# Two-layer graph attention with residual products and layer normalisation

A Trainium2 kernel in Tile, and a series of changes to it. Each change is traced through the code, then its result is given.

Nodes are sorted by in-degree into `NT` tiles of 128, and `slots` lists for each tile the table rows that its nodes attend to. Each layer gathers those rows by indirect DMA from the GpSimd queue into a ring of 28 or 40 row buffers, takes a softmax of the logits with ScalarE and VectorE, and sums the weighted rows partly by diagonal matmuls into PSUM and partly on VectorE. Layer 1 scatters its projected rows to `table2` and stores its transposed output in `h1_d`; layer 2 adds a residual product, normalises and scatters to `out`. Dense products and residuals share the two slots of tag `big` in `ps_big`. Dependencies tracked per buffer and the release of tile slots order the engines.

## The inputs

The reference program's inputs, by name, type and shape:

~~~text
x: float32 [10000, 768]
src: int32 [170000]
dst: int32 [170000]
L0_gnn_W1: float32 [768, 1024]
L0_gnn_a_src1: float32 [4, 256]
L0_gnn_a_dst1: float32 [4, 256]
L0_gnn_b1: float32 [1024]
L0_gnn_g1: float32 [1024]
L0_gnn_be1: float32 [1024]
L0_gnn_Wr1: float32 [768, 1024]
L0_gnn_br1: float32 [1024]
L0_gnn_W2: float32 [1024, 768]
L0_gnn_a_src2: float32 [1, 768]
L0_gnn_a_dst2: float32 [1, 768]
L0_gnn_b2: float32 [768]
L0_gnn_g2: float32 [768]
L0_gnn_be2: float32 [768]
L0_gnn_Wr2: float32 [1024, 768]
L0_gnn_br2: float32 [768]
~~~

## The kernel

This version passes the check below. Parts that the changes do not touch are left out, as marked.

~~~python
import itertools
import math
from contextlib import ExitStack, contextmanager
import concourse.bass as bass
import concourse.tile as tile
from concourse import mybir
from concourse._compat import with_exitstack
from concourse.bass import ds
from concourse.masks import make_identity
F32 = mybir.dt.float32
I32 = mybir.dt.int32
AF = mybir.ActivationFunctionType
OP = mybir.AluOpType
AX = mybir.AxisListType
P = 128
BANK = 512
BIG = 1.0e30
SLOPE = 0.2
EPS = 1e-5
NO_NODE = 1 << 20
DEGREES = 64
LISTS = 4
G = 4
RING1 = 28
RING2 = 40
LEAD = 3
ON_PE1 = 2
ON_PE = 3
def chunk_counts(n_edges):
    used = n_edges // P + 1
    return used, -(-used // P) * P + G
def slot_counts(n_nodes, n_edges):
    rate = max(n_edges / n_nodes - 1.0, 0.1)
    tails, term, below = [], math.exp(-rate), 0.0
    for k in range(DEGREES):
        below += term
        tails.append(max(n_nodes * (1.0 - below), 0.0))
        term *= rate / (k + 1)
    counts = []
    for t in range(-(-n_nodes // P)):
        room = t * P if t else 0.002
        k = next((k for k, m in enumerate(tails)
                  if m + 4.0 * math.sqrt(m * (1.0 - m / n_nodes)) * (t > 0) <= room), DEGREES - 3)
        counts.append(min(k + 1, DEGREES - 2))
    return counts
@with_exitstack
def gnn_kernel(ctx, tc, x, x_cols, src, dst, src_col, dst_col, W1, a_src1, a_dst1, b1, g1, be1, Wr1, br1,
               W2, a_src2, a_dst2, b2, g2, be2, Wr2, br2, out, n_edges):
    nc = tc.nc
    N, D0 = out.shape
    H1, DH1 = a_src1.shape
    H2, DH2 = a_src2.shape
    C1, C2 = H1 * DH1, H2 * DH2
    R1, R2 = C1 + 2 * H1, C2 + 2 * H2
    NT = -(-N // P)
    NP = NT * P
    NCH = src_col.shape[1]
    NA = dst.shape[0] // (P * P)
    CAPS = slot_counts(N, n_edges)
    SLOTS = [c + 1 for c in CAPS]
    FIRST = [sum(SLOTS[t + 1:]) for t in range(NT)]
    TOTAL = FIRST[0] + SLOTS[0]
    PSUM = bass.MemoryType.PSUM
    K0, K1 = D0 // P, C1 // P
    dram = ctx.enter_context(tc.tile_pool(name="dram", bufs=1, space=bass.MemoryType.DRAM))
    table1 = dram.tile([NP + 1, R1], F32, name="table1")
    table2 = dram.tile([NP + 1, R2], F32, name="table2")
    res2 = dram.tile([NP, C2], F32, name="res2")
    h1_d = dram.tile([NT, P, C1], F32, name="h1_d")
    shift = dram.tile([1, C2], F32, name="shift")
    order_d = [dram.tile([NP, 4], I32, name=f"order{i}_d") for i in range(LISTS)]
    consts = ctx.enter_context(tc.tile_pool(name="consts", bufs=1))
    ps_big = ctx.enter_context(tc.tile_pool(name="ps_big", bufs=2, space=PSUM))
    ps_tr = None
    @contextmanager
    def psum_for_transposes():
        nonlocal ps_tr
        with tc.tile_pool(name="ps_tr", bufs=2, space=PSUM) as ps_tr:
            yield
    ident = consts.tile([P, P], F32, name="ident")
    make_identity(nc, ident)
    node = consts.tile([P, P], F32, name="node")
    nc.gpsimd.iota(node, pattern=[[1, P]], base=0, channel_multiplier=0,
                   allow_small_or_imprecise_dtypes=True)
    eps = consts.tile([P, 1], F32, name="eps")
    nc.vector.memset(eps, EPS)
    slots = consts.tile([P, TOTAL], I32, name="slots")
    order = consts.tile([P, NT], I32, name="order")
    fits = consts.tile([1, 1], I32, name="fits")
    lift = consts.tile([P, 1], F32, name="lift")
    def spread(pool, v, name):
        n = v.shape[-1] if len(v.shape) == 1 else v.shape[0] * v.shape[1]
        b = pool.tile([P, n], F32, name=name)
        nc.scalar.dma_start(b, bass.AP(tensor=v.tensor, offset=v.offset, ap=[[0, P], [1, n]]))
        return b
    def weights(pool, w, name, more=0):
        k, n = w.shape
        s = pool.tile([P, k // P, n + more], F32, name=name)
        nc.sync.dma_start(s[:, :, :n], w.rearrange("(k p) n -> p k n", p=P))
        return s
    def transposed(pool, a, n, name):
        k = n // P
        aT = pool.tile([P, k, P], F32, name=name)
        for j in range(0, k, BANK // P):
            m = min(BANK // P, k - j)
            p = ps_tr.tile([P, BANK // P, P], F32, name="tr")
            for i in range(m):
                nc.tensor.transpose(p[:, i, :], a[:, (j + i) * P:(j + i + 1) * P], ident)
            nc.scalar.copy(aT[:, j:j + m, :], p[:, :m, :])
        return aT
    def product(aT, w, n):
        k = w.shape[1]
        p = ps_big.tile([P, 2 * BANK], F32, name="big")
        for c in range(0, n, BANK):
            e = min(n, c + BANK)
            for j in range(k):
                nc.tensor.matmul(p[:, c:e], aT[:, j, :], w[:, j, c:e], start=(j == 0), stop=(j == k - 1))
        return p
    def inverse_deviation(pool, a, n):
        k = -(-n // BANK)
        st = pool.tile([P, k, 6], F32, name="st")
        for j in range(k):
            nc.vector.bn_stats(st[:, j, :], a[:, j * (n // k):(j + 1) * (n // k)])
        mv = pool.tile([P, 2], F32, name="mv")
        nc.vector.bn_aggr(mv, st.rearrange("p k s -> p (k s)"))
        sd = pool.tile([P, 1], F32, name="sd")
        nc.scalar.activation(sd, mv[:, 1:2], AF.Sqrt, bias=eps)
        nc.vector.reciprocal(sd, sd)
        return mv[:, 0:1], sd
    def leaky(to, a):
        nc.vector.scalar_tensor_tensor(to, a, SLOPE, a, op0=OP.mult, op1=OP.max)
    def prepare():
        with tc.tile_pool(name="prep", bufs=1, side="right") as pool, \
                tc.tile_pool(name="prep2", bufs=2, side="right") as pool2:
            rows = pool.tile([P, NA, P], I32, name="rows")
            nc.sync.dma_start(rows, bass.AP(tensor=dst.tensor, offset=0, ap=[[P, P], [P * P, NA], [1, P]]))
            nxt = pool.tile([P, NA, P], I32, name="nxt")
            nc.sync.dma_start(nxt, bass.AP(tensor=dst.tensor, offset=1, ap=[[P, P], [P * P, NA], [1, P]]))
            info = pool.tile([P, NT, 4], I32, name="info")
# ... lines 140 to 142 left out
            fall = pool2.tile([P, NA * P], F32, name="less", bufs=1).rearrange("p (a e) -> p a e", e=P)
            nc.vector.tensor_tensor(fall, rows, nxt, op=OP.subtract)
            wrong = pool.tile([P, 3], F32, name="wrong")
            nc.vector.reduce_max(wrong[:, 0:1], fall.rearrange("p a e -> p (a e)"), axis=AX.X)
            last = pool.tile([P, NA], F32, name="last")
            nc.vector.tensor_copy(last, rows[:, :, P - 1])
            most = pool.tile([P, NA, P], F32, name="most")
            for a in range(NA):
                p = ps_tr.tile([P, BANK // P, P], F32, name="tr")
                nc.tensor.transpose(p[:, 0, :], last[:, a:a + 1].to_broadcast([P, P]), ident)
                nc.vector.tensor_copy(most[:, a, :], p[:, 0, :])
            NB = NT + 1
            ids = pool.tile([P, NB], F32, name="ids")
            nc.gpsimd.iota(ids, pattern=[[1, NB]], base=0, channel_multiplier=NT,
                           allow_small_or_imprecise_dtypes=True)
            whole = pool.tile([P, NB], F32, name="whole")
            rest = pool.tile([P, NB], F32, name="rest")
            at = pool.tile([P, NB], I32, name="at")
            W, STEP = 8, 3
            yield
            def remainder(j, m, chunk):
                below = pool2.tile([P, STEP, P], F32, name="below", bufs=1)
                nc.vector.tensor_tensor(below[:, :m], chunk[:, :m],
                                        ids[:, j:j + m, None].to_broadcast([P, m, P]), op=OP.is_lt)
                nc.vector.reduce_sum(rest[:, j:j + m], below[:, :m], axis=AX.X)
            asked = []
            for j in range(0, NB, STEP):
                m = min(STEP, NB - j)
                for i in range(j, j + m):
                    less = pool2.tile([P, NA * P], F32, name="less", bufs=1)
# ... lines 173 to 175 left out
                chunk = pool2.tile([P, STEP, P], I32, name="chunk")
# ... lines 177 to 186 left out
            first = pool.tile([P, NB], F32, name="first")
            nc.vector.scalar_tensor_tensor(first, whole, float(P), rest, op0=OP.mult, op1=OP.add)
            count = pool.tile([P, NT], F32, name="count")
# ... lines 190 to 192 left out
            D = DEGREES
            real = pool.tile([P, NT], F32, name="real")
            nc.vector.tensor_scalar(real, ids[:, :NT], float(N), None, op0=OP.is_lt)
            key = pool.tile([P, NT], F32, name="key")
            nc.vector.scalar_tensor_tensor(key, count, 1.0, real, op0=OP.add, op1=OP.mult)
            nc.vector.tensor_scalar(key, key, 0.0, float(D - 1), op0=OP.max, op1=OP.min)
            hot = pool.tile([P, NT, D], F32, name="hot")
            nc.vector.tensor_tensor(hot, key[:, :, None].to_broadcast([P, NT, D]),
                                    node[:, None, :D].to_broadcast([P, NT, D]), op=OP.is_equal)
            before = pool.tile([P, NT + 1, D], F32, name="before")
# ... lines 203 to 207 left out
            ones = pool.tile([P, P], F32, name="ones")
            nc.vector.memset(ones, 1.0)
            number = pool.tile([P, 1], F32, name="number")
            nc.gpsimd.iota(number, pattern=[[0, 1]], base=0, channel_multiplier=1,
                           allow_small_or_imprecise_dtypes=True)
            lower = pool.tile([P, P], F32, name="lower")
            nc.vector.tensor_scalar(lower, node, number, None, op0=OP.is_gt)
            yield
            p = ps_tr.tile([P, BANK // P, P], F32, name="tr")
            nc.tensor.matmul(p[:, 0, :D], ones, before[:, NT, :], start=True, stop=True)
            each = pool.tile([P, D], F32, name="each")
# ... lines 219 to 221 left out
            while s < D:
                more = pool.tile([P, D], F32, name=f"more{s}")
# ... lines 224 to 227 left out
            rank = pool.tile([P, NT], F32, name="rank")
            for j in range(0, NT, W):
                m = min(W, NT - j)
                p = ps_tr.tile([P, BANK // P, P], F32, name="tr").rearrange("p a b -> p (a b)")
                nc.tensor.matmul(p[:, :m * D], lower, hot[:, j:j + m, :], start=True, stop=False)
                nc.tensor.matmul(p[:, :m * D], ones, before[:, j:j + m, :], start=False, stop=True)
                place = pool2.tile([P, W, D], F32, name="place", bufs=1)
# ... lines 235 to 240 left out
            to = pool.tile([P, NT], I32, name="to")
            nc.vector.tensor_copy(to, rank)
            facts = pool.tile([P, NT, 4], I32, name="facts")
# ... lines 244 to 254 left out
            sorted_ = pool.tile([P, NT, 4], I32, name="sorted_")
            others = [pool.tile([P, NT, 4], I32, name=n) for n in ("rows", "nxt", "info")]
# ... lines 257 to 264 left out
            begin = pool.tile([P, NT], I32, name="begin")
            nc.vector.tensor_copy(begin, sorted_[:, :, 1])
            filled = pool.tile([P, NT], F32, name="filled")
            nc.vector.tensor_copy(filled, sorted_[:, :, 2])
            room = pool.tile([P, NT], F32, name="room")
# ... lines 270 to 276 left out
            worst = pool.tile([P, 1], F32, name="worst")
            nc.vector.reduce_max(worst, wrong, axis=AX.X)
            yield
            p = ps_tr.tile([P, BANK // P, P], F32, name="tr")
# ... lines 281 to 283 left out
            def listed(t, window):
                k = CAPS[t]
                have = pool2.tile([P, CAPS[0]], F32, name="have")
                nc.vector.tensor_scalar(have[:, :k], node[:, :k], filled[:, t:t + 1], None, op0=OP.is_lt)
                got = pool2.tile([P, CAPS[0]], F32, name="got")
                nc.vector.tensor_scalar(got[:, :k], window[:, :k], float(-NP), None, op0=OP.add)
                nc.vector.tensor_mul(got[:, :k], got[:, :k], have[:, :k])
                nc.vector.tensor_scalar_add(slots[:, FIRST[t] + 1:FIRST[t] + 1 + k], got[:, :k], float(NP))
                nc.vector.tensor_copy(slots[:, FIRST[t]:FIRST[t] + 1], order[:, t:t + 1])
            asked = []
            for t in range(NT):
                k = CAPS[t]
                window = pool2.tile([P, CAPS[0]], I32, name="window", bufs=10)
# ... lines 297 to 306 left out
            for r in asked:
                listed(*r)
    def gather(to, table, index, **more):
        nc.gpsimd.indirect_dma_start(out=to, out_offset=None, in_=table,
                                     in_offset=bass.IndirectOffsetOnAxis(ap=index, axis=0), **more)
    def divided(small, h_, acc, total, bias, heads, dh):
        inv = small.tile([P, heads], F32, name="inv")
        nc.vector.tensor_scalar(inv, total, 1e-16, None, op0=OP.add)
        nc.vector.reciprocal(inv, inv)
        for h in range(heads):
            s = slice(h * dh, (h + 1) * dh)
            if bias is None:
                nc.vector.tensor_scalar(h_[:, s], acc[:, s], inv[:, h:h + 1], None, op0=OP.mult)
            else:
                nc.vector.scalar_tensor_tensor(h_[:, s], acc[:, s], inv[:, h:h + 1], bias[:, s],
                                               op0=OP.mult, op1=OP.add)
    class Ring:
        def __init__(self, pool, table, row, size):
            self.table, self.size, self.issued = table, size, 0
            self.rows = pool.tile([P, size, row], F32, name="ring")
        def fetch(self, upto):
            for q in range(self.issued, min(upto, TOTAL)):
                gather(self.slot(q), self.table[:, :], slots[:, q:q + 1])
                self.issued = q + 1
        def slot(self, q):
            return self.rows[:, q % self.size, :]
        def parts(self, lo, hi):
            while lo < hi:
                r = lo % self.size
                m = min(hi - lo, self.size - r)
                yield lo, lo + m, self.rows[:, r:r + m, :]
                lo += m
    def logits(small, ring, lo, hi, ad, heads, c, top=None):
        n = hi - lo
        e = small.tile([P, ring.size, heads], F32, name="e")[:, :n]
# ... lines 342 to 345 left out
        new = small.tile([P, heads], F32, name="new")
        nc.vector.reduce_max(new, e.rearrange("p k h -> p h k"), axis=AX.X)
        if top is not None:
            nc.vector.tensor_max(new, new, top)
        nc.vector.tensor_tensor(e, e, new[:, None, :].to_broadcast([P, n, heads]), op=OP.subtract)
        nc.scalar.activation(e, e, AF.Exp)
        return e, new
    def normalised(small, e, heads):
        total = small.tile([P, heads], F32, name="total")
        nc.vector.reduce_sum(total, e.rearrange("p k h -> p h k"), axis=AX.X)
        nc.vector.tensor_scalar(total, total, 1e-16, None, op0=OP.add)
        nc.vector.reciprocal(total, total)
        nc.vector.tensor_mul(e, e, total[:, None, :].to_broadcast([P, e.shape[1], heads]))
    def weigh(acc, row, e, dh, first=None, shared=False):
        if shared:
            for h in range(e.shape[1]):
                s = slice(h * dh, (h + 1) * dh)
                nc.scalar.activation(row[:, s], row[:, s], AF.Copy, scale=e[:, h:h + 1])
            c = e.shape[1] * dh
            nc.vector.tensor_add(acc[:, :c], acc[:, :c], row[:, :c])
            return
        for h in range(e.shape[1]):
            s = slice(h * dh, (h + 1) * dh)
            nc.vector.scalar_tensor_tensor(acc[:, s], row[:, s], e[:, h:h + 1],
                                           (acc if first is None else first)[:, s], op0=OP.mult, op1=OP.add)
    def attend_parts(small, ring, acc, h_, ad, bias, heads, dh, t):
        c = heads * dh
        groups = -(-SLOTS[t] * 2 // ring.size)
        cuts = [FIRST[t] + SLOTS[t] * g // groups for g in range(groups + 1)]
        top = total = None
        nc.vector.memset(acc[:, :c], 0.0)
        for lo, hi in zip(cuts, cuts[1:]):
            e, new = logits(small, ring, lo, hi, ad, heads, c, top)
            part = small.tile([P, heads], F32, name="part")
            nc.vector.reduce_sum(part, e.rearrange("p k h -> p h k"), axis=AX.X)
            if top is not None:
                fade = small.tile([P, heads], F32, name="fade")
# ... lines 383 to 394 left out
    def deviation(small, a, n):
        k = -(-n // BANK)
        st = small.tile([P, k, 6], F32, name="st")
        for j in range(k):
            nc.vector.bn_stats(st[:, j, :], a[:, j * (n // k):(j + 1) * (n // k)])
        mv = small.tile([P, 2], F32, name="mv")
        nc.vector.bn_aggr(mv, st.rearrange("p k s -> p (k s)"))
        sd = small.tile([P, 1], F32, name="sd")
        nc.scalar.activation(sd, mv[:, 1:2], AF.Sqrt, bias=eps)
        return mv[:, 0:1], sd
    def scaled(to, a, n, mean_and_deviation, g, b):
        mean, inv = mean_and_deviation
        nc.vector.scalar_tensor_tensor(to, a[:, :n], mean, g, op0=OP.subtract, op1=OP.mult)
        nc.vector.reciprocal(inv, inv)
        nc.vector.scalar_tensor_tensor(to, to, inv, b, op0=OP.mult, op1=OP.add)
    def columns(to, a):
        p = ps_big.tile([P, 2 * BANK], F32, name="big").rearrange("p (k n) -> p k n", n=P)
        for i in range(to.shape[1]):
            nc.tensor.transpose(p[:, i, :], a[:, i * P:(i + 1) * P], ident)
        def move(j, e):
            return lambda: nc.scalar.copy(to[:, j:e, :], p[:, j:e, :])
        return [move(j, min(j + BANK // P, to.shape[1])) for j in range(0, to.shape[1], BANK // P)]
    def load(s, w):
        nc.sync.dma_start(s[:, :, :w.shape[1]], w.rearrange("(k p) n -> p k n", p=P))
    def spread_br1(pool, name):
        b = pool.tile([P, K1], F32, name="br1_c")
        with nc.allow_non_contiguous_dma(reason="1024 numbers"):
            nc.scalar.dma_start(b, br1.rearrange("(k p) -> p k", p=P))
        to = pool.tile([P, K1, P], F32, name=name)
        nc.vector.tensor_copy(to, b[:, :, None].to_broadcast([P, K1, P]))
        return to
    wp = ctx.enter_context(tc.tile_pool(name="wp", bufs=1, side="right"))
    w2, wr1 = (wp.tile([P, k, n], F32, name=s) for s, k, n in (("w2", K1, R2), ("wr1", K0, C1)))
    with tc.tile_pool(name="w1", bufs=1) as w1p, tc.tile_pool(name="l1", bufs=2) as io, \
            psum_for_transposes(), tc.manual_schedule():
        w1 = w1p.tile([P, K0, C1], F32, name="w1")
        xTs = {}
        def load_x(t):
            if t < NT:
                xTs[t] = io.tile([P, K0, P], F32, name="xT", bufs=3)
                nc.sync.dma_start(xTs[t], x_cols[t])
# ... lines 436 to 440 left out
        none = w1p.tile([P, R1], F32, name="none")[:1]
# ... lines 442 to 445 left out
        b1_b = w1p.tile([P, R1], F32, name="none")[:, :C1]
        nc.scalar.dma_start(b1_b, bass.AP(tensor=b1.tensor, offset=b1.offset, ap=[[0, P], [1, C1]]))
        def weight_steps():
# ... lines 449 to 452 left out
            for i, a in enumerate((a_src2, a_dst2)):
                vec = spread(w1p, a, "a2")
                for k in range(K1):
                    yield
                    m = io.tile([P, C1], F32, name="scr")[:, :C2]
# ... lines 458 to 462 left out
            row = io.tile([P, R1], F32, name="row")
            nc.scalar.copy(row[:, :R2], q[:, :R2])
            nc.vector.tensor_add(lift, row[:, C2:C2 + 1], row[:, C2 + 1:R2])
            nc.scalar.dma_start(shift, row[0:1, :C2])
        steps = itertools.zip_longest(prepare(), weight_steps())
        for t in range(NT):
            p = product(xTs.pop(t), w1, C1)
            row = io.tile([P, R1], F32, name="row")
            nc.scalar.copy(row[:, :C1], p[:, :C1])
            for i, vec in enumerate((as_b, ad_b)):
                m = io.tile([P, C1], F32, name="scr")
                nc.vector.tensor_mul(m, p[:, :C1], vec)
                for h in range(H1):
                    s = slice(h * DH1, (h + 1) * DH1)
                    nc.scalar.activation(m[:, s], m[:, s], AF.Copy,
                                         accum_out=row[:, C1 + i * H1 + h:C1 + i * H1 + h + 1])
            nc.gpsimd.tensor_add(row[:, :C1], row[:, :C1], b1_b)
            load_x(t + 2)
            nc.sync.dma_start(table1[t * P:(t + 1) * P, :], row)
            next(steps, None)
        for _ in steps:
            pass
    SLOTS, FIRST = SLOTS[::-1], FIRST[::-1]
    def nodes(t):
        return order[:, NT - 1 - t:NT - t]
    def ordered_layer1():
        with tc.tile_pool(name="b1", bufs=1) as pool, tc.tile_pool(name="small1", bufs=2) as small, \
                tc.tile_pool(name="ps_acc1", bufs=2, space=PSUM) as ps_acc, tc.manual_schedule():
            ring = Ring(pool, table1, R1, RING1)
            ring.fetch(SLOTS[0])
            def fetch_x(t):
                xt = pool.tile([P, D0], F32, name="xt", bufs=2)
                gather(xt, x[:, :], nodes(t))
                return xt
            xs = {t: fetch_x(t) for t in range(min(2, NT))}
            ring.fetch(RING1)
            g1_b, be1_b = (spread(pool, v, n) for v, n in ((g1, "g1"), (be1, "be1")))
            def transposed_x(t):
                to = pool.tile([P, K0, P], F32, name="xT", bufs=2)
                return to, columns(to, xs[t])
            def weights_of(t):
                n = SLOTS[t]
                e, _ = logits(small, ring, FIRST[t], FIRST[t] + n, ring.slot(FIRST[t])[:, C1 + H1:], H1, C1)
                yield e
                normalised(small, e, H1)
                acc = ps_acc.tile([P, 2 * BANK], F32, name="acc")
                diagonals = pool.tile([P, ON_PE1 * H1, P], F32, name="diagonals")
                for k in range(ON_PE1):
                    for i in range(H1):
                        nc.scalar.activation(diagonals[:, k * H1 + i, :], ident, AF.Copy, scale=e[:, k, i:i + 1])
                for k in range(ON_PE1):
                    for i in range(H1):
                        c, d = i * DH1, (i + 1) * DH1
                        nc.tensor.matmul(acc[:, c:d], diagonals[:, k * H1 + i, :],
                                         ring.slot(FIRST[t] + k)[:, c:d],
                                         start=(k == 0 and c % BANK == 0),
                                         stop=(k == ON_PE1 - 1 and (d % BANK == 0 or d == C1)),
                                         skip_group_check=True)
                yield acc
# ... lines 522 to 524 left out
            for t in range(NT + 1):
# ... lines 526 to 530 left out
                if last:
# ... lines 532 to 534 left out
                    hT = pool.tile([P, K1, P], F32, name="hT")
# ... lines 536 to 539 left out
                def dense():
                    nonlocal last, row, q
                    if last:
                        nc.sync.dma_start(h1_d[t - 1], hT.rearrange("p k n -> p (k n)"))
                        q = product(hT, w2, R2)
                        row = pool.tile([P, R2], F32, name="row")
                    last = [None, product(xT, wr1, C1), None] if live else None
                def next_x():
                    nonlocal xT, moves
                    if row is not None:
                        nc.scalar.copy(row, q[:, :R2])
                    if t + 1 < NT:
                        xT, moves = transposed_x(t + 1)
                events += [(ON_PE1 + 3, dense), (n * 3 // 4, next_x)]
                def due(k):
                    while events and events[0][0] <= k:
                        events.pop(0)[1]()
                if live:
                    h_ = pool.tile([P, C1], F32, name="h")
                    if whole:
                        e, acc = ready
                    else:
                        due(ON_PE1 + 3)
                        acc = ps_acc.tile([P, 2 * BANK], F32, name="acc")
                        ad = small.tile([P, H1], F32, name="ad")
                        nc.vector.tensor_copy(ad, ring.slot(FIRST[t])[:, C1 + H1:])
                        attend_parts(small, ring, acc, h_, ad, None, H1, DH1, t)
                    ready = []
                    ahead = iter(())
                    if whole and t + 1 < NT and SLOTS[t + 1] + LEAD <= ring.size:
                        ahead = weights_of(t + 1)
                    for k in range(n if whole else 0):
                        if k >= n - LEAD:
                            ready += itertools.islice(ahead, 1)
                        if k >= ON_PE1:
                            weigh(acc, ring.slot(FIRST[t] + k), e[:, k], DH1, shared=(k - ON_PE1) % 3)
                        ring.fetch(FIRST[t] + k + 1 + ring.size)
                        due(k)
                due(DEGREES)
                if row is not None:
                    nc.gpsimd.indirect_dma_start(
                        out=table2[:, :], out_offset=bass.IndirectOffsetOnAxis(ap=nodes(t - 1), axis=0),
                        in_=row, in_offset=None)
                if live:
                    last[0], last[2] = h_, acc if whole else h_
                    if t + 2 < NT:
                        xs[t + 2] = fetch_x(t + 2)
    def ordered_layer2():
        with tc.tile_pool(name="b2", bufs=1) as pool, tc.tile_pool(name="small2", bufs=2) as small, \
                tc.tile_pool(name="ps_acc2", bufs=2, space=PSUM) as ps_acc, tc.manual_schedule():
            ring = Ring(pool, table2, R2, RING2)
            ring.fetch(SLOTS[0])
            wr2, parts = w2[:, :, :C2], [wr1[:, k, :] for k in range(K0)]
            load(wr2, Wr2)
            b2_b, g2_b, be2_b = (spread(pool, v, n) for v, n in ((b2, "b2"), (g2, "g2"), (be2, "be2")))
            more = pool.tile([P, C2], F32, name="out")
            nc.scalar.dma_start(more, bass.AP(tensor=br2.tensor, offset=br2.offset, ap=[[0, P], [1, C2]]))
            nc.vector.tensor_add(be2_b, be2_b, more)
            brT = spread_br1(pool, "brT")
            more = pool.tile([P, C2], F32, name="out")
            nc.scalar.dma_start(more, shift.to_broadcast([P, C2]))
            nc.vector.tensor_add(b2_b, b2_b, more)
            def fetch_x(t):
                hT, xt = parts[t % 2], parts[2 + t % 2][:, :D0]
                nc.sync.dma_start(hT, h1_d[t])
                gather(xt, x[:, :], nodes(t))
                return hT.rearrange("p (k n) -> p k n", n=P), xt
            ones = pool.tile([1, P], F32, name="ones")
            nc.vector.memset(ones, 1.0)
            def weights_of(t):
                n = SLOTS[t]
                ad = small.tile([P, H2], F32, name="ad")
                nc.vector.tensor_add(ad, ring.slot(FIRST[t])[:, C2 + H2:], lift)
                e, _ = logits(small, ring, FIRST[t], FIRST[t] + n, ad, H2, C2)
                yield e
                normalised(small, e, H2)
                acc = ps_acc.tile([P, 2 * BANK], F32, name="acc")
                diagonals = pool.tile([P, ON_PE, P], F32, name="diagonals")
                for k in range(ON_PE):
                    nc.scalar.activation(diagonals[:, k, :], ident, AF.Copy, scale=e[:, k, :])
                for c in range(0, C2, BANK):
                    d = min(C2, c + BANK)
                    nc.tensor.matmul(acc[:, c:d], ones, b2_b[0:1, c:d], start=True, stop=False)
                for k in range(ON_PE):
                    for c in range(0, C2, BANK):
                        d = min(C2, c + BANK)
                        nc.tensor.matmul(acc[:, c:d], diagonals[:, k, :], ring.slot(FIRST[t] + k)[:, c:d],
                                         start=False, stop=(k == ON_PE - 1))
                yield acc
            def residual(t):
                hT, xt = fetch_x(t)
                r = ps_big.tile([P, 2 * BANK], F32, name="big")
                for c in range(0, C2, BANK):
                    d = min(C2, c + BANK)
                    nc.tensor.matmul(r[:, c:d], ident, xt[:, c:d], start=True, stop=False)
                    for j in range(K1):
                        nc.tensor.matmul(r[:, c:d], hT[:, j, :], wr2[:, j, c:d], start=False,
                                         stop=(j == K1 - 1))
                return r
            rs = {0: residual(0)}
            q = product(brT, wr2, C2)
            ring.fetch(RING2)
            last = None
            ready = []
            assert SLOTS[0] <= ring.size
            for t in range(NT + 1):
                live = t < NT
                n = SLOTS[t] if live else 0
                whole = live and n <= ring.size
                if whole and not ready:
                    ready = list(weights_of(t))
                if last:
                    h, r, mean_rows = last
                    scaled(h, mean_rows, C2, deviation(small, mean_rows, C2), g2_b, be2_b)
                    nc.vector.tensor_add(h, h, r[:, :C2])
                    mean, inv = deviation(small, h, C2)
                    o = pool.tile([P, C2], F32, name="out")
                def finish():
                    nc.vector.reciprocal(inv, inv)
                    less = small.tile([P, 1], F32, name="less")
                    nc.vector.scalar_tensor_tensor(less, mean, -1.0, inv, op0=OP.mult, op1=OP.mult)
                    nc.scalar.activation(o, h, AF.Identity, bias=less, scale=inv)
                if live:
                    r = rs.pop(t)
# ... lines 664 to 666 left out
                    else:
                        if last:
                            finish()
                        acc = ps_acc.tile([P, 2 * BANK], F32, name="acc")
                        ad = small.tile([P, H2], F32, name="ad")
                        nc.vector.tensor_add(ad, ring.slot(FIRST[t])[:, C2 + H2:], lift)
                        attend_parts(small, ring, acc, h_, ad, b2_b, H2, DH2, t)
                    ready = []
                    ahead = iter(())
                    if whole and t + 1 < NT and SLOTS[t + 1] + LEAD <= ring.size:
                        ahead = weights_of(t + 1)
                    for k in range(n if whole else 0):
                        if k >= n - LEAD:
                            ready += itertools.islice(ahead, 1)
                        if k >= ON_PE:
                            weigh(acc, ring.slot(FIRST[t] + k), e[:, k], DH2)
                        ring.fetch(FIRST[t] + k + 1 + ring.size)
                        if last and k == ON_PE + 1:
                            finish()
                        if not t and k == n - LEAD:
                            nc.vector.tensor_add(be2_b, be2_b, q[:, :C2])
                        if t + 1 < NT and not k:
                            rs[t + 1] = residual(t + 1)
                    if t + 1 < NT and t + 1 not in rs:
                        rs[t + 1] = residual(t + 1)
                elif last:
                    finish()
                if last:
                    nc.gpsimd.indirect_dma_start(
                        out=out, out_offset=bass.IndirectOffsetOnAxis(ap=nodes(t - 1), axis=0),
                        in_=o, in_offset=None, bounds_check=N - 1, oob_is_err=False)
                last = (h_, r, acc if whole else h_) if live else None
    def general_path():
        def scaled_norm(small, a, n, g, b):
            mean, inv = inverse_deviation(small, a, n)
            nc.vector.scalar_tensor_tensor(a, a, mean, g, op0=OP.subtract, op1=OP.mult)
            nc.vector.scalar_tensor_tensor(a, a, inv, b, op0=OP.mult, op1=OP.add)
        def plain_norm(small, a, n):
            mean, inv = inverse_deviation(small, a, n)
            nc.vector.tensor_scalar(a, a, mean, inv, op0=OP.subtract, op1=OP.mult)
        def after_layer1(work, small, acc, total, xt, wr1, w2, wr2, vec):
            b1_b, g1_b, be1_b, br1_b = vec
            h = work.tile([P, C1], F32, name="h")
            r = product(transposed(work, xt, D0, "xT"), wr1, C1)
            rb = work.tile([P, C1], F32, name="rb")
            nc.vector.tensor_add(rb, r[:, :C1], br1_b)
# ... lines 713 to 715 left out
            hT = transposed(work, h, C1, "hT")
            q = product(hT, w2, R2)
            row = work.tile([P, R2], F32, name="row")
            nc.scalar.copy(row, q[:, :R2])
# ... lines 720 to 722 left out
        def after_layer2(keep, small, acc, total, r2, vec):
            b2_b, g2_b, be2_b = vec
            h = keep.tile([P, C2], F32, name="h")
            divided(small, h, acc, total, b2_b, H2, DH2)
            scaled_norm(small, h, C2, g2_b, be2_b)
            nc.vector.tensor_add(h, h, r2)
            plain_norm(small, h, C2)
            return h
        def layer2_vectors(pool):
            b2_b, g2_b, be2_b, br2_b = (spread(pool, v, n) for v, n in
                                        ((b2, "b2"), (g2, "g2"), (be2, "be2"), (br2, "br2")))
            nc.vector.tensor_add(be2_b, be2_b, br2_b)
            return b2_b, g2_b, be2_b
        def rows_of(t):
            return min(P, N - t * P)
        def find_bounds(bounds):
            with tc.tile_pool(name="find", bufs=1) as pool:
                rows = pool.tile([P, NA, P], I32, name="rows")
                nc.sync.dma_start(rows, bass.AP(tensor=dst.tensor, offset=0,
                                                ap=[[P, P], [P * P, NA], [1, P]]))
                ends = pool.tile([P, 2, NA], F32, name="ends")
                nc.vector.tensor_reduce(ends[:, 0], rows, axis=AX.X, op=OP.min)
                nc.vector.tensor_reduce(ends[:, 1], rows, axis=AX.X, op=OP.max)
                least, most = (pool.tile([P, NA, P], F32, name=n) for n in ("least", "most"))
                for i, to in enumerate((least, most)):
                    for a in range(NA):
                        p = ps_tr.tile([P, BANK // P, P], F32, name="tr")
                        nc.tensor.transpose(p[:, 0, :], ends[:, i, a:a + 1].to_broadcast([P, P]), ident)
                        nc.vector.tensor_copy(to[:, a, :], p[:, 0, :])
                span = pool.tile([P, 2], F32, name="span")
# ... lines 753 to 755 left out
                hit = pool.tile([P, NA * P], F32, name="hit")
# ... lines 757 to 760 left out
                at = pool.tile([P, NA * P], F32, name="at")
                got = pool.tile([P, 2], F32, name="got")
# ... lines 763 to 770 left out
        def attend_chunks(keep, work, small, lists, table, row, heads, dh, t):
# ... lines 772 to 774 left out
            acc = keep.tile([P, row], F32, name="gacc")
            nc.sync.dma_start(acc, table[t * P:(t + 1) * P, :])
            top = keep.tile([P, heads], F32, name="top")
            nc.vector.tensor_copy(top, acc[:, c:c + heads])
            total = keep.tile([P, heads], F32, name="total")
            nc.vector.memset(total, 1.0)
            adm = keep.tile([P, 2 * heads], F32, name="adm")
            nc.vector.tensor_copy(adm[:, :heads], acc[:, c + heads:])
            tmp = small.tile([P, heads], F32, name="tmp")
# ... lines 784 to 789 left out
            with tc.For_i(lo, hi, G) as i:
                idx = small.tile([P, G], I32, name="idx")
                nc.vector.tensor_copy(idx, srcs[:, ds(i, G)])
                own = small.tile([P, G], F32, name="own")
                nc.vector.tensor_scalar(own, dsts[:, ds(i, G)], float(-t * P), None, op0=OP.add)
                xg = work.tile([P, G, row], F32, name="gx")
                for g in range(G):
                    gather(xg[:, g, :], table[:, :], idx[:, g:g + 1])
                hot = work.tile([P, G, P], F32, name="ghot")
                nc.vector.tensor_tensor(hot, node[:, None, :].to_broadcast([P, G, P]),
                                        own[:, :, None].to_broadcast([P, G, P]), op=OP.is_equal)
                off = work.tile([P, G, P], F32, name="off")
                nc.gpsimd.tensor_scalar(off, hot, BIG, -BIG, op0=OP.mult, op1=OP.add)
                hotT = work.tile([P, G, P], F32, name="hotT")
                ph = ps_tr.tile([P, BANK // P, P], F32, name="tr")
# ... lines 805 to 807 left out
                tops = small.tile([P, G, heads], F32, name="tops")
                for g in range(0, G, zg):
                    z = work.tile([P, zg, heads, P], F32, name="z")
# ... lines 811 to 813 left out
                    pz = ps_tr.tile([P, BANK // P, P], F32, name="tr")
# ... lines 815 to 818 left out
                best = small.tile([P, heads], F32, name="best")
                nc.vector.reduce_max(best, tops.rearrange("p g h -> p h g"), axis=AX.X)
                nc.vector.tensor_max(top, top, best)
                tmp = small.tile([P, heads], F32, name="tmp")
                nc.vector.tensor_add(tmp, top, adm[:, :heads])
                new = small.tile([P, heads], F32, name="gnew")
                leaky(new, tmp)
                fade = small.tile([P, heads], F32, name="gfade")
# ... lines 827 to 829 left out
                sel = ps_tr.tile([P, BANK // P, P], F32, name="tr").rearrange("p a b -> p (a b)")
# ... lines 831 to 833 left out
                e = small.tile([P, G, heads], F32, name="ge")
# ... lines 835 to 839 left out
                tot = ps_tr.tile([P, BANK // P, P], F32, name="tr")[:, 0, :heads]
                agg = ps_big.tile([P, 2 * BANK], F32, name="big")
                for g in range(G):
                    nc.tensor.matmul(tot, hot[:, g, :], e[:, g, :], start=(g == 0), stop=(g == G - 1))
                for g in range(G):
                    wt = work.tile([P, heads, P], F32, name="wt")
# ... lines 846 to 861 left out
        with ExitStack() as s:
            s.enter_context(psum_for_transposes())
            lp = s.enter_context(tc.tile_pool(name="lists", bufs=1))
            srcs = lp.tile([P, NCH], I32, name="srcs")
            nc.sync.dma_start(srcs, src_col)
            dsts = lp.tile([P, NCH], I32, name="dsts")
            nc.scalar.dma_start(dsts, dst_col)
            bounds = lp.tile([P, 2], I32, name="bounds")
# ... lines 870 to 873 left out
            with tc.tile_pool(name="gkeep", bufs=1) as keep, tc.tile_pool(name="gwork", bufs=1) as work, \
                    tc.tile_pool(name="gsmall", bufs=1) as small:
                for t in range(NT):
                    xt = keep.tile([P, D0], F32, name="xt")
# ... lines 878 to 885 left out
            with tc.tile_pool(name="gv2", bufs=1) as vp, tc.tile_pool(name="gkeep2", bufs=1) as keep, \
                    tc.tile_pool(name="gwork2", bufs=1) as work, tc.tile_pool(name="gsmall2", bufs=1) as small:
                vec2 = layer2_vectors(vp)
                for t in range(NT):
                    r2 = keep.tile([P, C2], F32, name="r2")
# ... lines 891 to 902 left out
_FLOATS = ["W1", "a_src1", "a_dst1", "b1", "g1", "be1", "Wr1", "br1",
           "W2", "a_src2", "a_dst2", "b2", "g2", "be2", "Wr2", "br2"]
def kernel(**inputs):
# ... lines 906 to 912 left out
    def filled(a, n, value):
        b = np.full(n * P, value, a.dtype)
        b[:a.shape[0]] = a
        return b.reshape(n, P)
# ... lines 917 to 933 left out
    args = [nc.dram_tensor(k, a.shape, mybir.dt.from_np(a.dtype), kind="ExternalInput").ap()
            for k, a in arrays.items()]
    out = nc.dram_tensor("out_0_dram", shape, F32, kind="ExternalOutput").ap()
# ... lines 937 to 941 left out
~~~

## The check

Each version is built for the chip and then run in the instruction-level simulator with its race detector on. The run must end, and the outputs must be finite and agree with the reference within bounds. A version can fail by a data race (a PSUM bank conflict among them), a semaphore race, a deadlock, NaN or inf, wrong values, a read of memory that it has not written, or a refusal by the build. The simulator fills memory that was never written with NaN and refuses most reads of bytes that still belong to an earlier tile. Tile gives a tile its slot at its first write; tiles of one tag take their slots in the order in which the code first writes them, while other ready work may be reordered; a deadlock over slots is found when the kernel is built.

## Change 1, to the kernel above

~~~diff
--- before.py
+++ after.py
@@ -637,7 +637,6 @@
                                          stop=(j == K1 - 1))
                 return r
             rs = {0: residual(0)}
-            q = product(brT, wr2, C2)
             ring.fetch(RING2)
             last = None
             ready = []
@@ -684,6 +683,7 @@
                         if last and k == ON_PE + 1:
                             finish()
                         if not t and k == n - LEAD:
+                            q = product(brT, wr2, C2)
                             nc.vector.tensor_add(be2_b, be2_b, q[:, :C2])
                         if t + 1 < NT and not k:
                             rs[t + 1] = residual(t + 1)
~~~

The change moves `q = product(brT, wr2, C2)` from before the layer 2 loop to the first tile's step `k == n - LEAD`, just ahead of the addition that reads `q`. Two things are to be checked: whether a `ps_big` slot can become free for `q` at its first write there, and whether `be2_b` receives `q` before the first `scaled` call that reads it.

`ps_big` is opened with `bufs=2`, so tag `big` has two slots. `rs = {0: residual(0)}` writes the first, and its reader `nc.vector.tensor_add(h, h, r[:, :C2])` stands in trip t = 1. At t = 0, `k` = 0, `rs[t + 1] = residual(t + 1)` writes the second, read by the same line in trip t = 2. `ON_PE` = 3 rows go to the matmuls and `weigh` takes the rest, so in a first tile that leaves `weigh` any row, `n` exceeds `LEAD` = 3 and step `n - LEAD` follows step 0. `q` is therefore third in first-write order, and 2 of 2 slots are held.

`be2_b` receives `q` in trip 0 and `scaled` reads it in trip 1, so the order of values is right. That same edge closes a circle. The first matmul of `q` waits for the slot of `residual(0)`. That slot waits for the `tensor_add`, which reads the `h` that `scaled` writes. `scaled` waits for the addition into `be2_b`, and that addition reads `q`. The slot of `residual(1)` waits behind the same `be2_b`. No slot can ever come free.

Verdict: it deadlocks.

Result: the version deadlocked.

~~~text
DeadlockException: Deadlock detected!
Tile big_23589 (needed by I-23590, InstMatmult from kernel.py::117) is waiting for a slot of tag 'big' (without tag= or offset=, a tile's tag is its name) of pool 'ps_big' (bufs=2); all of that tag's slots are held by big_23393, big_23539.
If the tiles on a line above must be live at the same time, raise bufs= for their tag or give some of them another tag.
  line 937, in kernel: with tile.TileContext(nc) as tc:
~~~

## Change 2, to the kernel above

~~~diff
--- before.py
+++ after.py
@@ -588,7 +588,7 @@
         with tc.tile_pool(name="b2", bufs=1) as pool, tc.tile_pool(name="small2", bufs=2) as small, \
                 tc.tile_pool(name="ps_acc2", bufs=2, space=PSUM) as ps_acc, tc.manual_schedule():
             ring = Ring(pool, table2, R2, RING2)
-            ring.fetch(SLOTS[0])
+            ring.fetch(RING2)
             wr2, parts = w2[:, :, :C2], [wr1[:, k, :] for k in range(K0)]
             load(wr2, Wr2)
             b2_b, g2_b, be2_b = (spread(pool, v, n) for v, n in ((b2, "b2"), (g2, "g2"), (be2, "be2")))
~~~

The change makes the first `ring.fetch` of `ordered_layer2` ask for `RING2` rows instead of `SLOTS[0]`, ahead of the weight and vector loads. Two things are to be checked: whether every `table2` row gathered by that call has been written by layer 1 first, and whether each of those gathers lands in a ring slot holding no row still to be read.

Every gather in `fetch` reads `self.table[:, :]`, the whole of `table2`, whatever its `q`. Layer 1 writes that table by `nc.gpsimd.indirect_dma_start` from the same queue. The Trainium skill's page "DMA: Bandwidth & Descriptors" says that a shared queue does not order two DMAs and that a wait on the first one's completion does. The dependency tracked on `table2` supplies that wait. Rows from `SLOTS[0]` to 39 name the same source at the same point as the rows below `SLOTS[0]`, so they carry the same waits.

`slot(q)` picks buffer `q % self.size` with a size of 40, so rows 0 to 39 fill forty different buffers once each. The later `ring.fetch(RING2)` then finds an empty range. The next request, at t = 0 and `k` = 0, asks for 41 rows: row 40 goes to buffer 0, traced after the logits and the matmul that read row 0, and it waits for them.

These gathers need nothing that layer 2 computes, so standing ahead of the loads and of `fetch_x` they close no circle.

Verdict: it passes the check.

Result: the version passed the check.

## Change 3, to the kernel above

~~~diff
--- before.py
+++ after.py
@@ -602,7 +602,7 @@
             def fetch_x(t):
                 hT, xt = parts[t % 2], parts[2 + t % 2][:, :D0]
                 nc.sync.dma_start(hT, h1_d[t])
-                gather(xt, x[:, :], nodes(t))
+                gather(xt, x[:, :], order[:, t:t + 1])
                 return hT.rearrange("p (k n) -> p k n", n=P), xt
             ones = pool.tile([1, P], F32, name="ones")
             nc.vector.memset(ones, 1.0)
~~~

The change makes `fetch_x` in `ordered_layer2` gather `xt` with column `t` of `order` instead of with `nodes(t)`. Two things are to be checked: whether the rows in `xt` belong to the same nodes as `h1_d[t]` and the ring rows of tile `t`, and whether each write to `parts[2 + t % 2]` waits for the matmuls that read its earlier contents.

`listed` copies `order[:, t:t + 1]` into column `FIRST[t]` of `slots` while `FIRST` is still in its original order. After `SLOTS, FIRST = SLOTS[::-1], FIRST[::-1]`, the ring rows of tile t belong to column `NT - 1 - t` of `order`, which is what `nodes(t)` returns. Layer 1 gathers its `x` rows with `nodes(t)` and stores its results by the same reversed index in `h1_d[t - 1]`. The scatter to `out` uses `nodes(t - 1)`. The new `fetch_x` takes column t instead: for t = 0 the ring rows, `h1_d[0]` and the output rows belong to column `NT - 1`, and `xt` to column 0. The two columns agree in the middle tile alone, and only for an odd `NT`.

The index `parts[2 + t % 2]` is untouched. Tile t + 2 rewrites the buffer of tile t, and that write is traced after the matmuls of `residual(t)` and waits for them, so there is no race.

The matmul of `ident` with `xt[:, c:d]` opens `r`, and `nc.vector.tensor_add(h, h, r[:, :C2])` adds it. Each node outside the middle tile receives another row's features, and the output is wrong.

Verdict: it gives wrong values.

Result: the version gave wrong values.

~~~text
output 0 (10000, 768): relative error 9.140e-01 (under 2e-2 is asked for); farthest at (6186, 523): 1.3039015531539917 for -3.6152381896972656
~~~
